# A change to a kernel

A Trainium2 kernel in raw Bass. Each change is traced through the code before it is run; then its result is given, and at the end why.

## The inputs

From the reference program:

~~~python
kernel_name = 'mk_gps_d1_gnn_r8_a39a78'
~~~

The reference program's inputs, by name, type and shape:

~~~text
x: float32 [6250, 256]
src: int32 [100000]
dst: int32 [100000]
L0_gnn_W: float32 [256, 256]
L0_gnn_conv_bias: float32 [256]
L0_gnn_ln_weight: float32 [256]
L0_gnn_ln_bias: float32 [256]
L0_gnn_prelu_a: float32 [1]
L0_mix_t: float32 [4]
L0_mix_w_qkv: float32 [256, 384]
L0_mix_mem_kv: float32 [2, 4, 32, 4]
L0_mix_w_out: float32 [128, 256]
L0_mix_b_out: float32 [256]
L0_mix_g_out: float32 [256]
L0_mix_g_pre: float32 [256]
L0_ffn_gamma: float32 [256]
L0_ffn_beta: float32 [256]
L0_ffn_Wr: float32 [256, 8]
L0_ffn_br: float32 [8]
L0_ffn_W1: float32 [8, 256, 512]
L0_ffn_b1: float32 [8, 512]
L0_ffn_W2: float32 [8, 512, 256]
L0_ffn_b2: float32 [8, 256]
~~~

## The kernel

This version passes the check below. Parts that the changes do not touch are left out, as marked.

~~~python
import concourse.bass as bass
from concourse import mybir
from contextlib import ExitStack
f32, i32, bf16, f16 = mybir.dt.float32, mybir.dt.int32, mybir.dt.bfloat16, mybir.dt.float16
ALU, ACT, AX = mybir.AluOpType, mybir.ActivationFunctionType, mybir.AxisListType
P = 128
N, E, D = 6250, 100000, 256
NX, HID, EPS = 8, 512, 1e-5
HEADS, DH, MEM = 4, 32, 4
KC = D // P
HC = HID // P
T = -(-N // P)
TAIL = N - (T - 1) * P
NP = T * P
GC = 4
GE = GC * P
NG = -(-E // GE)
GH = NG // 2
WIN = 96
# ... lines 20 to 32 stand in the diff
assert ACCW >= (N // WIN + 1) * WIN and ND < GH and NG == 2 * GH and NG == 4 * T and NC % (2 * OHC) == 0 and T % 4 == 1
PADNODE = 8191
SW = -(-N // WIN)
NTILE = (2 * N + NX * (P - 1)) // P
NSTEP = NTILE + 1
assert (NTILE - 1) % 4 == 0
IB = 7
NB = 7
assert 2 * T == 2 * NB * IB
ZS = 16
UN = 4
U = T // UN
W1ROW = KC * HID + HC
def build(nc, a_x, a_src, a_dst, a_gw, a_cb, a_lnw, a_lnb, a_pre, a_wqkv, a_mk, a_mv, a_wout, a_bout,
          a_gout, a_gpre, a_gamma, a_beta, a_wr, a_br, a_w1, a_w2, a_b2, a_out):
    table = nc.dram_tensor("table", (N, D), f32, kind="Internal").ap()
    outside = nc.dram_tensor("outside", (P, NC), f32, kind="Internal").ap()
    results = nc.dram_tensor("results", (2 * N + NTILE * P, D), f32, kind="Internal").ap()
    with ExitStack() as ctx:
        def sb(name, shape, dt=f32):
            return ctx.enter_context(nc.sbuf_tensor(name, shape, dt))
        def semaphore(phase, name):
            phase.append(nc.alloc_semaphore(name))
            return phase[-1]
        def over(phase):
            nc.clear_and_free_semaphores(phase)
            nc.all_engine_barrier()
        R1 = sb("R1", [P, T * D])
        R2 = sb("R2", [P, KC * NP])
        R3 = sb("R3", [P, KC * ACCW])
        RG = sb("RG", [P, 4 * W1ROW])
        x_all = R1[:, 0:T * D].rearrange("p (t f) -> p t f", f=D)
        zT = R2[:, :].rearrange("p (k n) -> p k n", k=KC)
        y_all = x_all
        o_all = x_all
        adj = [R1[:, b * T * P:(b + 1) * T * P].rearrange("p (j n) -> p j n", n=P) for b in range(2)]
        def o_tile(t):
            return zT[:, :, bass.ds(t * P, P)]
        def halved(ap):
            return ap.rearrange("p (k n) -> p k n", k=KC)
        acc = R3[:, :].rearrange("p (k n) -> p k n", k=KC)
        grows = RG[:, 0:16 * D].rearrange("p (s f) -> p s f", f=D)
        dstrel = sb("dstrel", [P, NG + 1, GC])
        dslow = R1[:, 0:NC].rearrange("p (g c) -> p g c", c=GC)
        gw = RG[:, 4 * D:6 * D].rearrange("p (k n) -> p k n", k=KC)
        cbias, lnw, lnb = (RG[:, k * D:(k + 1) * D] for k in (6, 7, 8))
        stats = RG[:, 9 * D:9 * D + 6 * T].rearrange("p (t s) -> p t s", s=6)
        mv = RG[:, 9 * D + 6 * T:9 * D + 8 * T].rearrange("p (t s) -> p t s", s=2)
        srci = sb("srci", [P, NG, GC], i32)
        idxb = sb("idxb", [P, GC], i32)
        base_i = sb("base_i", [1, NG], i32)
        off_i = sb("off_i", [1, GC, GH], i32)
        first_i = sb("first_i", [1, GH], i32)
        slo = sb("slo", [P, MD])
        iokey = sb("iokey", [P, T * DW], f16)
        ohk = sb("ohk", [P, 2, T * DW], bf16)
        ohs = sb("ohs", [P, 3, P], bf16)
        zrow = sb("zrow", [P, 3, ZC, D])
        vsl = sb("vsl", [P, 2, P + 1])
        flag_i = sb("flag_i", [1, 1], i32)
# ... lines 93 to 99 stand in the diff
        wqkv = sb("wqkv", [P, KC, 384])
        gpre = sb("gpre", [P, KC])
        gamma = sb("gamma", [P, KC])
        beta = sb("beta", [P, KC])
        wr = sb("wr", [P, KC, NX])
        wout = sb("wout", [P, D])
        cw = wout
        bout = sb("bout", [P, D])
        gout = sb("gout", [P, D])
        pre = sb("pre", [P, 1])
        brr = sb("brr", [P, NX])
        mk = sb("mk", [P, MEM])
        mvv = sb("mvv", [P, MEM])
        deg = sb("deg", [P, T])
        dinv = sb("dinv", [P, T])
        rstd = sb("rstd", [P, T])
        zs_s = sb("zs_s", [P, T])
        zs_b = sb("zs_b", [P, T])
        cq = sb("cq", [P, T])
        x1s = sb("x1s", [P, T])
        x1b = sb("x1b", [P, T])
        ssq = sb("ssq", [P, T])
        sa = sb("sa", [P, T])
        sc = sb("sc", [P, T])
        sd = sb("sd", [P, T])
        slot = sb("slot", [P, 4, D])
        slotb = sb("slotb", [P, 2, D])
        ksl = sb("ksl", [P, 2, P])
        esl = sb("esl", [P, 2, P])
        qsl = esl
        qtl = vsl[:, :, 0:P]
        small = sb("small", [P, 64])
        S_t = sb("S_t", [P, 2, GC, WIN])
        ps = [ctx.enter_context(nc.psum_tensor(f"ps{i}", [P, 512], f32)) for i in range(8)]
        def window(k):
            return ps[k][:, 0:KC * WIN].rearrange("p (h w) -> p h w", h=KC)
        class Chain:
            def __init__(self, eng, s, start=0):
                self.eng, self.s, self.n = eng, s, start
            def done(self, ins):
                self.n = self.n + 1
                ins.then_inc(self.s, 1)
                self.eng.wait_ge(self.s, self.n)
        dst_ld = R3[:, 0:1024].bitcast(i32).rearrange("p (h e) -> p h e", h=2)
        src_ld = R3[:, 1024:2048].bitcast(i32).rearrange("p (h e) -> p h e", h=2)
# ... lines 145 to 149 left out
        dTi = R3[:, 7000:7000 + NC].bitcast(i32)
        hiI = R3[:, 7800:7800 + NC].bitcast(i32)
        loI = R3[:, 8600:8600 + NC].bitcast(i32)
# ... lines 153 to 164 left out
        iwin_i = slotb[:, 1, 0:P].bitcast(i32)
        cols = sb("cols", [P, 16])
        least, cut, bad = (sb(name, [P, GC]) for name in ("least", "cut", "bad"))
        inblk = S_t[:, :, :, :].rearrange("p s c w -> p (s c w)")[:, 400:400 + P]
        isd = sb("isd", [P, 2])
        iokey_i = S_t[:, :, :, :].rearrange("p s c w -> p (s c w)").bitcast(i32)[:, 0:T * DW]
# ... lines 171 to 173 left out
        with nc.Block() as block:
# ... lines 175 to 229 left out
            def _(act):
# ... lines 231 to 252 left out
                def sums(t, u):
                    act.activation(slot[:, u, :], x_all[:, bass.ds(t, 1), :].rearrange("p a f -> p (a f)"),
                                   ACT.Copy, accum_out=total_x[:, bass.ds(t, 1)]).then_inc(sum_ok, 1)
                    act.wait_ge(sum_ok, t + 1)
                def squares(t, u):
                    act.activation(slot[:, u, :], x_all[:, bass.ds(t, 1), :].rearrange("p a f -> p (a f)"),
# ... lines 259 to 276 left out
                        act.wait_ge(tw[h], turn * 16)
                        act.wait_ge(zt_ps, q * 4 - 12)
                    for u in range(4):
                        act.activation(zslot[:, 4 * h + u, :],
                                       x_all[:, bass.ds(q * 4 + u, 1), :].rearrange("p a f -> p (a f)"),
                                       ACT.Identity, bias=zs_b[:, bass.ds(q * 4 + u, 1)],
                                       scale=zs_s[:, bass.ds(q * 4 + u, 1)]).then_inc(z_ok, 1)
                for h in range(4):
                    z_tiles(h, h, 0)
                with nc.scalar.Fori(1, T // ZS) as i:
                    for h in range(4):
                        z_tiles(i * 4 + h, h, i)
                act.wait_ge(tw[0], T // ZS * 16)
                act.wait_ge(zt_ps, T - ZS)
                act.activation(zslot[:, 0, :], x_all[:, T - 1, :], ACT.Identity, bias=zs_b[:, T - 1:T],
                               scale=zs_s[:, T - 1:T]).then_inc(z_ok, 1)
            @block.gpsimd
            def _(pool):
                n = 0
                def step(ins):
                    nonlocal n
                    n += 1
                    ins.then_inc(pl, 1)
                    pool.wait_ge(pl, n)
                step(nc.gpsimd.memset(ident[:, :], 0.0))
                step(nc.gpsimd.affine_select(out=ident[:, :], in_=ident[:, :], compare_op=ALU.not_equal, fill=1.0,
                                             base=0, pattern=[[-1, P]], channel_multiplier=1))
                pool.sem_inc(const, 1)
                step(nc.gpsimd.iota(iox[:, :, :], pattern=[[1, P], [0, OHC]], base=0, channel_multiplier=0,
                                    allow_small_or_imprecise_dtypes=True))
                step(nc.gpsimd.iota(iwin_i, pattern=[[1, P]], base=0, channel_multiplier=0))
                step(nc.gpsimd.tensor_copy(iwin[:, :], iwin_i))
                pool.sem_inc(const, 1)
                step(nc.gpsimd.memset(ones[:, :], 1.0))
                step(nc.gpsimd.affine_select(out=tri[:, :], in_=ones[:, :], compare_op=ALU.is_gt, fill=0.0,
                                             base=0, pattern=[[1, P]], channel_multiplier=-1))
                step(nc.gpsimd.affine_select(out=valid[:, :], in_=ones[:, 0:1], compare_op=ALU.is_gt, fill=0.0,
                                             base=TAIL, pattern=[[0, 1]], channel_multiplier=-1))
                step(nc.gpsimd.memset(inblk, 0.0))
                for a, b in DBLK:
                    step(nc.gpsimd.tensor_copy(inblk[:, a:b], ident[:, a:a + 1].to_broadcast([P, b - a])))
                step(nc.gpsimd.affine_select(out=isd[:, 0:1], in_=ones[:, 0:1], compare_op=ALU.is_gt, fill=0.0,
                                             base=ND, pattern=[[0, 1]], channel_multiplier=-1))
                step(nc.gpsimd.affine_select(out=isd[:, 1:2], in_=ones[:, 0:1], compare_op=ALU.is_ge, fill=float(WIN // DW),
                                             base=-ND, pattern=[[0, 1]], channel_multiplier=1))
# ... lines 322 to 330 stand in the diff
                nc.gpsimd.memset(acc[:, :, N:ACCW], 0.0).then_inc(pl, 1)
                def own_rows(t):
                    pool.wait_ge(zt_ok, t + 5)
                    nc.gpsimd.tensor_copy(acc[:, :, bass.ds(t * P, P)], zT[:, :, bass.ds(t * P, P)]).then_inc(pl, 1)
                with nc.gpsimd.Fori(0, U) as i:
                    for u in range(0, UN, 2):
                        own_rows(i * UN + u)
                pool.wait_ge(zt_ok, T + 4)
                nc.gpsimd.tensor_copy(acc[:, :, (T - 1) * P:N], zT[:, :, (T - 1) * P:N]).then_inc(pl, 1)
                pool.wait_ge(pl, n + 2 + U * UN // 2)
            @block.tensor
            def _(pe):
                pe.sem_inc(oh_free, 2)
                pe.sem_inc(zt_ok, 4)
                pe.wait_ge(const, 1)
                for n, arr in enumerate((dstf, relf, srcf)):
                    if n == 1:
                        pe.wait_ge(const, 3)
                        pe.wait_ge(least_ok, 1)
                        nc.tensor.matmul(ps[6][0:GH, 500:501], inblk[0:GH, 0:GH], least[0:GH, 0:1], start=True,
                                         stop=True).then_inc(first_ok, 1)
                    pe.wait_ge(rel_ok, n + 1)
                    for h in range(2):
                        for c in range(GC):
                            last = nc.tensor.transpose(ps[2 * n + h][:, c * GH:(c + 1) * GH],
                                                       arr[0:GH, h, c * P:(c + 1) * P], ident[0:GH, 0:GH])
                        last.then_inc(tr_ok, 1)
                pe.wait_ge(rel_ok, 4)
                for k in range(4):
                    nc.tensor.transpose(ps[6][0:1, k * GH:(k + 1) * GH], cols[0:GH, k:k + 1], ident[0:GH, 0:GH])
                pe.wait_ge(tr_ev, 1)
                for k in range(GC + 1):
                    last = nc.tensor.transpose(ps[0][0:1, k * GH:(k + 1) * GH], cols[0:GH, 4 + k:5 + k],
                                               ident[0:GH, 0:GH])
                last.then_inc(bt_ok, 1)
                pe.wait_ge(oh_ok, 1)
                nc.tensor.matmul(ps[7][:, 0:T], zeroB, zeroB[:, 0:T], start=True, stop=False)
                with nc.tensor.Fori(0, OHB // 2) as i:
                    for k in range(2):
                        pe.wait_ge(oh_ok, i * 2 + (k + 2))
                        for c in range(OHC):
                            last = nc.tensor.matmul(ps[7][:, 0:T], ohlo[k][:, :, c], ohhi[k][:, :, c],
                                                    start=False, stop=False)
                        last.then_inc(oh_free, 1)
                nc.tensor.matmul(ps[7][:, 0:T], zeroB, zeroB[:, 0:T], start=False, stop=True).then_inc(deg_ok, 1)
# ... lines 376 to 387 left out
            def _(v):
# ... lines 389 to 395 left out
                h = slice(0, GH)
# ... lines 397 to 456 left out
                def rsqrt3(outs):
# ... lines 458 to 463 left out
                    for k, out in enumerate(outs):
                        piece = slice(k * T, (k + 1) * T)
# ... lines 466 to 478 left out
                rsqrt3((rstd[:, :], cq[:, :], dinv[:, :]))
                ch.done(nc.vector.tensor_tensor(zs_s[:, :], rstd[:, :], dinv[:, :], ALU.mult))
                ch.done(nc.vector.tensor_tensor(zs_b[:, :], negmean, zs_s[:, :], ALU.mult))
                v.sem_inc(aff_ok, 1)
                ch.done(nc.vector.tensor_tensor(sc[:, :], deg[:, :], dinv[:, :], ALU.mult))
                ch.done(nc.vector.scalar_tensor_tensor(cq[:, :], cq[:, :], float(D) ** 0.5, sc[:, :], ALU.mult,
                                                       ALU.mult))
                ch.done(nc.vector.tensor_scalar(x1s[:, :], rstd[:, :], 1.0, None, ALU.add))
                ch.done(nc.vector.tensor_tensor(x1b[:, :], negmean, rstd[:, :], ALU.mult))
                v.wait_ge(const, 4)
                ch.done(nc.vector.tensor_scalar(negbig[:, :], valid[:, :], 1e30, -1e30, ALU.mult, ALU.add))
                v.wait_ge(w_in, 16 * 12)
                for k in range(KC):
                    ch.done(nc.vector.tensor_scalar(wqkv[:, k, :], wqkv[:, k, :], gpre[:, k:k + 1], None, ALU.mult))
                v.wait_ge(slow_out, 16)
                def keep(t, u):
                    v.wait_ge(zt_ps, t + 1)
                    nc.vector.tensor_copy(zT[:, :, bass.ds(t * P, P)],
                                          ps[u][:, 0:D].rearrange("p (k n) -> p k n", k=KC)).then_inc(zt_ok, 1)
                with nc.vector.Fori(0, U) as i:
                    for u in range(UN):
                        if u % 2 == 1:
                            v.wait_ge(zt_ps, i * UN + (u + 1))
                            nc.vector.tensor_copy(acc[:, :, bass.ds((i * UN + u) * P, P)],
                                                  ps[u][:, 0:D].rearrange("p (k n) -> p k n", k=KC))
                        keep(i * UN + u, u)
                keep(T - 1, 0)
        over(phase)
        rs = cq
        negM = small[:, 1:2]
        mrow = slotb[:, 0, 0:P]
        emk = small[:, 4:4 + MEM]
        emT = sb("emT", [MEM, P])
        mvT = sb("mvT", [MEM, P + 1])
        cn = slotb[:, 0, P:2 * P]
        cnT = slotb[:, 1, 0:P]
        key = dstrel[:, 0:ND, :].rearrange("p g c -> p (g c)")
        zero16 = slotb[:, 1, P:2 * P].bitcast(bf16)
        spare = slot[:, 2:4, :].rearrange("p s f -> p (s f)")
        hotk = [ohk[:, 0, :], ohk[:, 1, :], spare[:, 0:196].bitcast(bf16), spare[:, 196:392].bitcast(bf16)]
        hots = [ohs[:, 0, :], ohs[:, 1, :], ohs[:, 2, :], spare[:, 392:392 + P // 2].bitcast(bf16)]
        xring = [slot[:, 0, :], slot[:, 1, :], slotb[:, 0, :]]
        XR = len(xring)
        junk = slotb[:, 1, 0:P].bitcast(bf16)
        psK = [ps[2], ps[3]]
        psD = ps[4]
# ... lines 525 to 536 stand in the diff
            return range(n * (q - lo) // (hi - lo), n * (q - lo + 1) // (hi - lo))
        def chunks(q):
            for (g0, g1), lo, hi in zip(DBLK, BUILT, BUILT[1:]):
                for m in share(q, lo, hi, (g1 - g0) * GC):
                    yield g0 * GC + m
        def products(q):
            for b in range(NDB):
                for j in share(q, USED[b], USED[b + 1], T):
                    yield b, j
        def block_of(m):
            return next(b for b, (g0, g1) in enumerate(DBLK) if m < g1 * GC)
        phase = []
        with nc.Block() as block:
            got = [semaphore(phase, f"a_rows{k}") for k in range(16)]
            pe_done = semaphore(phase, "a_group_multiplied")
            s_ok = semaphore(phase, "a_onehots")
            acc_ok = semaphore(phase, "a_group_added")
            key_ok = semaphore(phase, "a_chunk_onehots")
            cnt_ps = semaphore(phase, "a_chunk_counted")
            cnt_ok = semaphore(phase, "a_chunk_added")
            clear = semaphore(phase, "a_counts_cleared")
            z_in = [semaphore(phase, f"a_z_rows{k}") for k in range(3)]
            z_used = semaphore(phase, "a_z_rows_used")
            blk_ps = semaphore(phase, "a_block_multiplied")
            blk_ok = semaphore(phase, "a_block_added")
            k_ps = semaphore(phase, "a_keys_psum")
            k_max = semaphore(phase, "a_keys_max")
            kv_ps = semaphore(phase, "a_kv_psum")
            v_ok = semaphore(phase, "a_values_copied")
            ks_ok = semaphore(phase, "a_keys_less_max")
            ex_ok = semaphore(phase, "a_keys_exp")
            cx_ok = semaphore(phase, "a_context_added")
            m_ok = semaphore(phase, "a_max_ready")
            mem_ok = semaphore(phase, "a_memory_exp")
            mid_pe = semaphore(phase, "a_setup_products")
            mid_dve = semaphore(phase, "a_setup_vector")
            q_ps = semaphore(phase, "a_q_psum")
            q_top = semaphore(phase, "a_q_max")
            q_sub = semaphore(phase, "a_q_less_max")
            q_exp = semaphore(phase, "a_q_exp")
            q_sum = semaphore(phase, "a_q_sum")
            q_inv = semaphore(phase, "a_q_sum_inverse")
            q_n = semaphore(phase, "a_q_normed")
            qt_ps = semaphore(phase, "a_qT_psum")
            qt_ok = semaphore(phase, "a_qT_copied")
            o_ps = semaphore(phase, "a_o_psum")
            o_ok = semaphore(phase, "a_o_ready")
            sq_ok = semaphore(phase, "a_o_squared")
            xs_in = [semaphore(phase, f"a_x{k}") for k in range(XR)]
            xb_ok = semaphore(phase, "a_x_plus_norm")
            on_ok = semaphore(phase, "a_attention_normed")
            res_ok = semaphore(phase, "a_residual_summed")
            root_in = semaphore(phase, "a_root_in")
            root_ok = semaphore(phase, "a_root_done")
            dv = semaphore(phase, "a_dve_order")
            zero_ok = semaphore(phase, "a_zero_ready")
            late = semaphore(phase, "a_late_weights_in")
            @block.sync
            def _(sp):
                def z_rows(b, zc):
                    i = b * NZC + zc
                    if i >= 3:
                        sp.wait_ge(z_used, i - 2)
                    lo, n = zc * ZC, min(ZC, T - zc * ZC)
                    if lo + n < T:
                        sp.dma_start(zrow[:, i % 3, 0:n, :], table[lo * P:(lo + n) * P, :]
                                     .rearrange("(t p) f -> p t f", p=P)).then_inc(z_in[i % 3], 16)
                    else:
                        sp.dma_start(zrow[0:TAIL, i % 3, 0, :], table[lo * P:N, :]).then_inc(z_in[i % 3], 16)
                def x_tile(t):
                    if t >= XR:
                        sp.wait_ge(res_ok, t - XR + 1)
                    if t < T - 1:
                        sp.dma_start(xring[t % XR], a_x[t * P:(t + 1) * P, :]).then_inc(xs_in[t % XR], 16)
                    else:
                        sp.dma_start(xring[t % XR][0:TAIL, :], a_x[t * P:N, :]).then_inc(xs_in[t % XR], 16)
                for q in range(-2, GQ - 2):
                    for b, j in products(q + 2):
                        if j % ZC == 0:
                            z_rows(b, j // ZC)
                    for t in share(q + 2, D0, D1, T):
                        x_tile(t)
                sp.wait_ge(pe_done, GQ - 2)
                sp.dma_start(gw, a_gw.rearrange("(k p) n -> p k n", p=P)).then_inc(late, 16)
                sp.dma_start(cbias, a_cb.unsqueeze(0).to_broadcast([P, D])).then_inc(late, 16)
                sp.dma_start(lnw, a_lnw.unsqueeze(0).to_broadcast([P, D])).then_inc(late, 16)
                sp.wait_ge(pe_done, GQ - 1)
                sp.dma_start(lnb, a_lnb.unsqueeze(0).to_broadcast([P, D])).then_inc(late, 16)
                sp.wait_ge(late, 16 * 4)
            @block.gpsimd
            def _(pool):
                for q in range(GQ):
# ... lines 629 to 635 stand in the diff
                        ).then_inc(got[s], 16)
            @block.tensor
            def _(pe):
                def aggregate(q):
                    pe.wait_ge(s_ok, q + 1)
                    if q >= 2:
# ... lines 642 to 648 stand in the diff
                                                    S_t[:, q % 2, c, :], start=c == 0, stop=c == GC - 1)
                    last.then_inc(pe_done, 1)
                def count(m):
                    pe.wait_ge(key_ok, m + 1)
                    if m >= 2:
                        pe.wait_ge(cnt_ok, m - 1)
                    nc.tensor.matmul(psK[m % 2][:, 0:T * DW], hots[m % 4], hotk[m % 4], start=True,
                                     stop=True).then_inc(cnt_ps, 1)
                def product(b, j):
                    i, s = b * NZC + j // ZC, j % ZC
                    if s == 0:
                        pe.wait_ge(z_in[i % 3], i // 3 * 16 + 16)
                    if j == 0:
                        pe.wait_ge(cnt_ok, DBLK[b][1] * GC)
                        if b > 0:
                            pe.wait_ge(blk_ok, b)
                        else:
                            pe.wait_ge(zero_ok, 1)
                        nc.tensor.matmul(psD[:, 0:D], zero16[:, 0:P], zero16, start=True, stop=False)
                    n = P if j < T - 1 else TAIL
                    for h in range(KC):
                        last = nc.tensor.matmul(psD[:, h * P:(h + 1) * P], zrow[0:n, i % 3, s, h * P:(h + 1) * P],
                                                adj[b % 2][0:n, j, :], start=False, stop=False)
                    if s == ZC - 1 or j == T - 1:
                        last.then_inc(z_used, 1)
                    if j == T - 1:
                        nc.tensor.matmul(psD[:, 0:D], zero16[:, 0:P], zero16, start=False,
                                         stop=True).then_inc(blk_ps, 1)
                def keys(t):
                    if t >= 2:
                        pe.wait_ge(k_max, t - 1)
                    for k in range(KC):
                        last = nc.tensor.matmul(psA[t % 2][:, 0:P], zT[:, k, t * P:(t + 1) * P], wqkv[:, k, P:2 * P],
                                                start=k == 0, stop=k == KC - 1)
                    last.then_inc(k_ps, 1)
                def keys_values(t):
                    if t >= 2:
                        pe.wait_ge(ks_ok, t - 1)
                        pe.wait_ge(v_ok, t - 1)
                    for k in range(KC):
                        last = nc.tensor.matmul(psA[t % 2], zT[:, k, t * P:(t + 1) * P], wqkv[:, k, P:3 * P],
                                                start=k == 0, stop=k == KC - 1)
                    last.then_inc(kv_ps, 1)
                def context(t):
                    pe.wait_ge(ex_ok, t + 1)
# ... lines 694 to 703 left out
                def flip(t):
# ... lines 705 to 707 left out
                    nc.tensor.transpose(psT, ksl[:, t % 2, :], ident[:, :]).then_inc(qt_ps, 1)
# ... lines 709 to 713 left out
                def attention(q):
                    for t in share(q, A0, A1, T):
                        keys(t)
                    if q == A1:
                        pe.wait_ge(mid_dve, 1)
                        nc.tensor.transpose(psC[:, 0:P], cn, ident[:, :]).then_inc(mid_pe, 1)
                    if q == A1 + 1:
                        pe.wait_ge(mid_dve, 2)
                        nc.tensor.matmul(psA[1][:, 0:P], ones[:, :], cn, start=True, stop=True).then_inc(mid_pe, 1)
# ... lines 723 to 725 left out
                    if q == C0:
# ... lines 727 to 729 left out
                    for s in share(q, C0, C1, T + 1):
# ... lines 731 to 734 left out
                    if q == C1 + 1:
                        pe.wait_ge(mid_dve, 4)
                        nc.tensor.transpose(psT, cn, ident[:, :]).then_inc(mid_pe, 1)
                    if q == C1 + 2:
# ... lines 739 to 741 left out
                    for s in share(q, B0, B1, T + 3):
# ... lines 743 to 748 left out
                for q in range(GQ):
# ... lines 750 to 758 left out
            def _(act):
# ... lines 760 to 771 left out
                def keys_exp(t):
                    act.activation(esl[:, t % 2, :], ksl[:, t % 2, :], ACT.Exp).then_inc(ex_ok, 1)
# ... lines 774 to 792 left out
                for q in range(GQ):
# ... lines 794 to 796 left out
                    if q == A1:
                        act.wait_ge(m_ok, 1)
                        act.activation(emk, mk[:, :], ACT.Exp, bias=negM).then_inc(mem_ok, 1)
                    for s in share(q, C0, C1, T + 1):
# ... lines 801 to 803 left out
                    for s in share(q, B0, B1, T + 3):
# ... lines 805 to 810 left out
                    if q == B1:
# ... lines 812 to 814 left out
                    for t in share(q, D0, D1, T):
                        x_plus_norm(t)
            @block.vector
            def _(v):
                ch = Chain(v, dv)
                def onehots(q):
                    if q >= 2:
                        v.wait_ge(pe_done, q - 1)
                    nc.vector.tensor_tensor(
                        S_t[:, q % 2, :, :], dstrel[:, ND + q, :].unsqueeze(2).to_broadcast([P, GC, WIN]),
# ... lines 825 to 834 left out
                def add_block(b, groups):
                    at = nc.vector.value_load(first_i[0:1, DBLK[b][0]:DBLK[b][0] + 1], min_val=0, max_val=N - 1)
# ... lines 837 to 846 left out
                def chunk_add(m):
# ... lines 848 to 852 left out
                    if m == DBLK[b][0] * GC:
# ... lines 854 to 857 left out
                def keys_max(t):
                    v.wait_ge(k_ps, t + 1)
                    scale = cq[:, t:t + 1]
                    if t == 0:
                        nc.vector.tensor_scalar(cn, psA[0][:, 0:P], scale, None, ALU.mult).then_inc(k_max, 1)
# ... lines 863 to 865 left out
                    nc.vector.scalar_tensor_tensor(cn[0:n, :], psA[t % 2][0:n, 0:P], scale[0:n, :], cn[0:n, :], ALU.mult,
                                                   ALU.max).then_inc(k_max, 1)
                def keys_less_max(t):
# ... lines 869 to 871 left out
                    nc.vector.scalar_tensor_tensor(ksl[:, t % 2, :], psA[t % 2][:, 0:P], cq[:, t:t + 1], mrow, ALU.mult,
                                                   ALU.subtract).then_inc(ks_ok, 1)
                def heads(ap):
                    return ap.rearrange("p (h d) -> p h d", h=HEADS)
# ... lines 876 to 882 left out
                def query_less_max(t):
                    v.wait_ge(q_top, t + 1)
                    nc.vector.tensor_tensor(heads(qsl[:, t % 2, :]), heads(psQ),
                                            top(t).unsqueeze(2).to_broadcast([P, HEADS, DH]),
# ... lines 887 to 890 left out
                def query_inverse(t):
                    v.wait_ge(q_sum, t + 1)
                    nc.vector.reciprocal(tot(t), tot(t)).then_inc(q_inv, 1)
                def query_norm(t):
                    v.wait_ge(q_inv, t + 1)
                    if t >= 2:
                        v.wait_ge(qt_ps, t - 1)
                    nc.vector.tensor_tensor(heads(ksl[:, t % 2, :]), heads(qsl[:, t % 2, :]),
                                            tot(t).unsqueeze(2).to_broadcast([P, HEADS, DH]), ALU.mult).then_inc(q_n, 1)
                def out_row(t):
                    v.wait_ge(o_ps, t + 1)
                    nc.vector.tensor_tensor(o_tile(t), halved(psO), halved(bout[:, :]), ALU.add).then_inc(o_ok, 1)
                def attention_norm(t):
                    nc.vector.scalar_tensor_tensor(o_tile(t), o_tile(t), rs[:, t:t + 1], halved(gout[:, :]), ALU.mult,
                                                   ALU.mult).then_inc(on_ok, 1)
                def residual(t):
                    v.wait_ge(xb_ok, t + 1)
                    v.wait_ge(on_ok, t + 1)
                    nc.vector.tensor_tensor(o_tile(t), o_tile(t), halved(xring[t % XR]), ALU.add).then_inc(res_ok, 1)
                def attention(q):
                    for t in share(q, A0, A1, T):
                        keys_max(t)
                    if q == A1:
                        v.wait_ge(k_max, T)
                        v.sem_inc(mid_dve, 1)
                        v.wait_ge(mid_pe, 1)
                        ch.done(nc.vector.tensor_reduce(small[:, 0:1], psC[:, 0:P], AX.X, ALU.max))
                        ch.done(nc.vector.tensor_reduce(small[:, 2:3], mk[:, :], AX.X, ALU.max))
                        ch.done(nc.vector.tensor_tensor(small[:, 0:1], small[:, 0:1], small[:, 2:3], ALU.max))
                        ch.done(nc.vector.tensor_scalar(negM, small[:, 0:1], -1.0, None, ALU.mult))
                        v.sem_inc(m_ok, 1)
                        ch.done(nc.vector.tensor_scalar(cn, ident[:, :], small[:, 0:1], None, ALU.mult))
                        v.sem_inc(mid_dve, 1)
                    if q == A1 + 1:
                        v.wait_ge(mid_pe, 2)
                        ch.done(nc.vector.tensor_copy(mrow, psA[1][:, 0:P]))
                        v.wait_ge(mid_pe, 3)
                        ch.done(nc.vector.tensor_copy(emT[:, :], psA[0][0:MEM, 0:P]))
                        ch.done(nc.vector.tensor_copy(mvT[:, 0:P], psA[0][0:MEM, P:2 * P]))
                        v.sem_inc(mid_dve, 1)
                    for s in share(q, C0, C1, T + 1):
                        if s < T:
                            keys_less_max(s)
                    if q == C1:
                        v.wait_ge(cx_ok, T)
# ... lines 936 to 942 stand in the diff
                        ch.done(nc.vector.tensor_copy(cnT, psT))
                        v.sem_inc(mid_dve, 1)
                    if q == C1 + 2:
                        v.wait_ge(mid_pe, 5)
                        ch.done(nc.vector.tensor_copy(cw[:, :], psO))
                        v.sem_inc(mid_dve, 1)
                    for s in share(q, B0, B1, T + 3):
                        if s < T:
                            query_max(s)
                        if 0 <= s - 1 < T:
                            query_sum(s - 1)
                        if s < T:
                            query_less_max(s)
                        if 0 <= s - 1 < T:
                            query_inverse(s - 1)
                        if 0 <= s - 3 < T:
                            out_row(s - 3)
                        if 0 <= s - 1 < T:
                            query_norm(s - 1)
                    if q == B1:
                        v.wait_ge(sq_ok, T)
                        ch.done(nc.vector.tensor_scalar(sc[:, :], ssq[:, :], 1e-24, None, ALU.max))
                        v.sem_inc(root_in, 1)
                    if q == B1 + 1:
                        v.wait_ge(root_ok, 1)
                        ch.done(nc.vector.reciprocal(rs[:, :], sa[:, :]))
                        ch.done(nc.vector.tensor_tensor(sd[:, :], rs[:, :], rs[:, :], ALU.mult))
                        ch.done(nc.vector.tensor_tensor(sd[:, :], sd[:, :], sc[:, :], ALU.mult))
                        ch.done(nc.vector.tensor_scalar(sd[:, :], sd[:, :], -0.5, 1.5, ALU.mult, ALU.add))
                        ch.done(nc.vector.scalar_tensor_tensor(rs[:, :], rs[:, :], float(D) ** 0.5, sd[:, :], ALU.mult,
                                                               ALU.mult))
                    for t in share(q, D0, D1, T):
                        attention_norm(t)
                        if t >= 1:
                            residual(t - 1)
                    if q == GQ - 1:
                        residual(T - 1)
                nc.vector.memset(zero16, 0.0).then_inc(zero_ok, 1)
                nc.vector.memset(vsl[:, :, P:P + 1], 1.0)
# ... lines 982 to 993 stand in the diff
                ch.done(nc.vector.tensor_scalar(key, key, -1.0, None, ALU.add))
                for m in range(3):
                    chunk_onehots(m)
                blocks = 0
                for q in range(GQ):
                    if q >= 1:
                        add(q - 1, blocks)
                    if q in USED[1:]:
                        add_block(blocks, q)
                        blocks += 1
                    if q + 1 < GQ:
                        onehots(q + 1)
                    for m in chunks(q):
                        chunk_add(m)
                        if m + 3 < MD:
                            chunk_onehots(m + 3)
                    attention(q)
                add(GQ - 1, blocks)
        over(phase)
        phase = []
        with nc.Block() as block:
            rows_in = [semaphore(phase, f"s_rows{k}") for k in range(GC)]
            idx_ok = semaphore(phase, "s_indices")
            turns = semaphore(phase, "s_turns")
            hot_ok = semaphore(phase, "s_onehots")
            prod_ok = semaphore(phase, "s_products")
            sum_ok = semaphore(phase, "s_added")
            dv = semaphore(phase, "s_dve_order")
            slow_in = semaphore(phase, "s_outside_in")
            dcur = small[:, 16:16 + GC]
            @block.sync
            def _(sp):
                flag = nc.sync.value_load(flag_i[0:1, 0:1], min_val=0, max_val=1)
                with nc.sync.If(flag > 0):
                    sp.dma_start(dslow.rearrange("p g c -> p (g c)"), outside).then_inc(slow_in, 16)
                    sp.wait_ge(slow_in, 16)
            @block.gpsimd
            def _(pool):
                flag = nc.gpsimd.value_load(flag_i[0:1, 0:1], min_val=0, max_val=1)
                with nc.gpsimd.If(flag > 0):
                    with nc.gpsimd.Fori(0, NG) as g:
                        pool.wait_ge(sum_ok, g * SW + 1)
                        nc.gpsimd.tensor_copy(idxb[:, :], srci[:, bass.ds(g, 1), :].rearrange("p g c -> p (g c)"))\
                            .then_inc(idx_ok, 1)
                        pool.wait_ge(idx_ok, g + 1)
# ... lines 1039 to 1047 left out
            def _(pe):
                flag = nc.tensor.value_load(flag_i[0:1, 0:1], min_val=0, max_val=1)
                with nc.tensor.If(flag > 0):
                    with nc.tensor.Fori(0, NG) as g:
# ... lines 1052 to 1056 left out
                        with nc.tensor.Fori(0, SW) as w:
                            pe.wait_ge(hot_ok, g * SW + w + 1)
                            for h in range(KC):
                                for c in range(GC):
                                    last = nc.tensor.matmul(window(2)[:, h, :], grows[:, c, h * P:(h + 1) * P],
                                                            S_t[:, 0, c, :], start=c == 0, stop=c == GC - 1)
                            last.then_inc(prod_ok, 1)
            @block.vector
            def _(v):
                v.sem_inc(sum_ok, 1)
                flag = nc.vector.value_load(flag_i[0:1, 0:1], min_val=0, max_val=1)
                with nc.vector.If(flag > 0):
                    v.wait_ge(slow_in, 16)
                    with nc.vector.Fori(0, NG) as g:
# ... lines 1071 to 1074 left out
                        with nc.vector.Fori(0, SW) as w:
                            nc.vector.tensor_tensor(S_t[:, 0, :, :], dcur.unsqueeze(2).to_broadcast([P, GC, WIN]),
# ... lines 1077 to 1086 left out
        aw, bw, a1 = slot[:, 2, :], slot[:, 3, :], small[:, 20:21]
# ... lines 1088 to 1106 left out
        pos_i, part_i = (rt[:, 600 + 100 * k:600 + 100 * k + 2 * T].bitcast(i32) for k in range(2))
# ... lines 1108 to 1110 left out
        held_i = rt[:, 1120:1120 + NTILE].bitcast(i32)
        tl_i = rt[:, 1230:1230 + NX].bitcast(i32)
        flat = S_t[:, :, :, :].rearrange("p s c w -> p (s c w)")
        ints = flat.bitcast(i32)
# ... lines 1115 to 1134 left out
        with nc.Block() as block:
# ... lines 1136 to 1141 left out
            part = semaphore(phase, "r_partial_sums")
# ... lines 1143 to 1203 left out
            def _(pe):
# ... lines 1205 to 1221 left out
                for n in range(2):
                    pe.wait_ge(part, n + 1)
# ... lines 1224 to 1241 left out
                def logits(t):
                    pe.wait_ge(f_ok, t + 1)
                    for k in range(KC):
                        last = nc.tensor.matmul(psL[:, t * NX:(t + 1) * NX], slot[:, 2 + t % 2, k * P:(k + 1) * P],
# ... lines 1246 to 1276 left out
            def _(act):
                act.wait_ge(root_in, 1)
                act.activation(small[:, 30:31], small[:, 31:32], ACT.Sqrt).then_inc(root_ok, 1)
                def negative(t):
# ... lines 1281 to 1283 left out
                    act.activation(slotb[:, t % 2, :], slot[:, t % 2, :], ACT.Relu, scale=-1.0).then_inc(ng_ok, 1)
                def flipped(t):
# ... lines 1286 to 1288 left out
                    act.activation(slot[:, 2 + t % 2, :], psF[t % 2][:, 0:D], ACT.Copy).then_inc(f_ok, 1)
# ... lines 1290 to 1322 left out
            def _(pool):
# ... lines 1324 to 1333 left out
                def residual(t):
                    pool.wait_ge(v_ok, t + 1)
                    nc.gpsimd.tensor_tensor(o_tile(t), o_tile(t), halved(slot[:, t % 2, :]), ALU.add).then_inc(xa_ok, 1)
# ... lines 1337 to 1349 left out
            def _(v):
# ... lines 1351 to 1382 left out
                v.sem_inc(part, 1)
# ... lines 1384 to 1396 left out
                v.sem_inc(part, 1)
# ... lines 1398 to 1415 left out
                def shifted(t):
# ... lines 1417 to 1420 left out
                    nc.vector.scalar_tensor_tensor(slot[:, t % 2, :], psW[t % 2][:, 0:D], dinv[:, t:t + 1], bx, ALU.mult,
# ... lines 1422 to 1517 left out
                def place(r):
                    if r >= 2:
                        v.wait_ge(pl_free, r - 1)
                    here = slice(r * OHC, (r + 1) * OHC)
                    wide, tall = [P, NTILE, OHC], [P, P, OHC]
                    nc.vector.tensor_tensor(hi1[r % 2], hi16[:, here].unsqueeze(1).to_broadcast(wide), iox16[:, 0:NTILE, :],
# ... lines 1524 to 1526 left out
                    nc.vector.tensor_tensor(hv1[r % 2][:, NTILE:2 * NTILE, :], hi1[r % 2],
                                            tcol[:, here].unsqueeze(1).to_broadcast(wide), ALU.mult).then_inc(pl_tile, 1)
# ... lines 1529 to 1727 left out
def kernel(x, src, dst, L0_gnn_W, L0_gnn_conv_bias, L0_gnn_ln_weight, L0_gnn_ln_bias, L0_gnn_prelu_a, L0_mix_t,
# ... lines 1729 to 1735 left out
    memory = np.asarray(L0_mix_mem_kv).reshape(2, HEADS * DH, MEM)
# ... lines 1737 to 1756 left out
~~~

## The check

Each version is built for the chip and then run in the instruction-level simulator with its race detector on. The run must end, and the outputs must be finite and agree with the reference within bounds. A version can fail by a data race, a semaphore race, a deadlock, NaN or inf, wrong values, a read of memory that it has not written, or a refusal by the build. The simulator fills memory that was never written with NaN and refuses most reads of bytes that still belong to an earlier tile.

## Change 1, to the kernel above

~~~diff
--- before.py
+++ after.py
@@ -20,13 +20,14 @@
 NC = NG * GC
 OHC = 14
 OHB = NC // OHC
-DBLK = ((0, 27), (27, 38), (38, 46), (46, 53), (53, 59))
+DBLK = ((0, 27), (27, 38), (38, 46), (46, 53), (53, 59), (59, 65), (65, 70))
 ND = DBLK[-1][1]
 NDB = len(DBLK)
 DW = 8
 DLIM = P - DW
 MD = ND * GC
 GQ = NG - ND
+FIRST = (1 - GQ) % 4
 ZC = 2
 NZC = -(-T // ZC)
 ACCW = N + P
@@ -93,7 +94,6 @@
         ident = sb("ident", [P, P])
         ones = sb("ones", [P, P])
         tri = sb("tri", [P, P])
-        bmask = sb("bmask", [P, P])
         iwin = sb("iwin", [P, P])
         valid = sb("valid", [P, 1])
         negbig = sb("negbig", [P, 1])
@@ -322,9 +322,6 @@
                 pool.sem_inc(const, 1)
                 step(nc.gpsimd.iota(iokey_i, pattern=[[1, T * DW]], base=0, channel_multiplier=0))
                 step(nc.gpsimd.tensor_copy(iokey[:, :], iokey_i))
-                step(nc.gpsimd.memset(bmask[:, :], 0.0))
-                for h in range(HEADS):
-                    step(nc.gpsimd.memset(bmask[h * DH:(h + 1) * DH, h * DH:(h + 1) * DH], 1.0))
                 pool.sem_inc(const, 1)
                 pool.wait_ge(deg_ok, 1)
                 pool.wait_ge(slow_out, 16)
@@ -525,12 +522,12 @@
         psA = [ps[5][:, 0:D], ps[6][:, 0:D]]
         psQ, psT, psO = ps[5][:, 0:P], ps[6][:, 0:P], ps[7][:, 0:D]
         psC = ps[7]
-        A0, A1 = 0, 25
-        C0, C1 = 27, 62
-        B0, B1 = 64, 112
-        D0, D1 = 114, GQ
-        BUILT = (0, 45, 67, 89, 108, 123)
-        USED = (45, 67, 89, 108, 123, GQ - 1)
+        A0, A1 = 0, 23
+        C0, C1 = 25, 45
+        B0, B1 = 48, 98
+        D0, D1 = 100, GQ
+        BUILT = (0, 45, 63, 76, 88, 98, 108, 116)
+        USED = (45, 63, 76, 88, 98, 108, 116, GQ - 1)
         def share(q, lo, hi, n):
             if not lo <= q < hi:
                 return range(0)
@@ -629,7 +626,7 @@
                     if q >= 4:
                         pool.wait_ge(pe_done, q - 3)
                     for c in range(GC):
-                        s = 4 * (q % 4) + c
+                        s = 4 * ((q + FIRST) % 4) + c
                         nc.gpsimd.indirect_dma_start(
                             out=grows[:, s, :], out_offset=None, in_=table,
                             in_offset=bass.IndirectOffsetOnAxis(ap=srci[:, ND + q, c:c + 1], axis=0),
@@ -642,7 +639,7 @@
                         pe.wait_ge(acc_ok, q - 1)
                     for h in range(KC):
                         for c in range(GC):
-                            s = 4 * (q % 4) + c
+                            s = 4 * ((q + FIRST) % 4) + c
                             if h == 0:
                                 pe.wait_ge(got[s], (q // 4) * 16 + 16)
                             last = nc.tensor.matmul(window(q % 2)[:, h, :], grows[:, s, h * P:(h + 1) * P],
@@ -936,7 +933,13 @@
                         ch.done(nc.vector.reciprocal(small[:, 3:4], psC[:, P:P + 1]))
                         ch.done(nc.vector.tensor_scalar(cn, psC[:, 0:P], small[:, 3:4], float(DH) ** -0.5, ALU.mult,
                                                         ALU.mult))
-                        ch.done(nc.vector.tensor_tensor(cn, cn, bmask[:, :], ALU.mult))
+                        for h in range(HEADS):
+                            mine = slice(h * DH, (h + 1) * DH)
+                            if h > 0:
+                                last = nc.vector.memset(cn[mine, 0:h * DH], 0.0)
+                            if h < HEADS - 1:
+                                last = nc.vector.memset(cn[mine, (h + 1) * DH:P], 0.0)
+                        ch.done(last)
                         v.sem_inc(mid_dve, 1)
                     if q == C1 + 1:
                         v.wait_ge(mid_pe, 4)
@@ -982,12 +985,13 @@
                 nc.vector.memset(mvT[:, P:P + 1], 1.0)
                 onehots(0)
                 node = srci[:, 0:ND, :].rearrange("p g c -> p (g c)")
-                part, high = slot[:, 0, 0:MD].bitcast(i32), slot[:, 1, 0:MD]
+                wide = slot[:, :, :].rearrange("p s f -> p (s f)")
+                part, high = wide[:, 0:MD].bitcast(i32), wide[:, 2 * D:2 * D + MD]
                 ch.done(nc.vector.tensor_scalar(part, node, P - 1, None, ALU.bitwise_and))
                 ch.done(nc.vector.tensor_copy(slo[:, :], part))
                 ch.done(nc.vector.tensor_scalar(part, node, 7, None, ALU.arith_shift_right))
                 ch.done(nc.vector.tensor_copy(high, part))
-                near = ksl[:, :, :].rearrange("p s f -> p (s f)")[:, 0:MD]
+                near = S_t[:, 1, :, :].rearrange("p c w -> p (c w)")[:, 0:MD]
                 ch.done(nc.vector.tensor_scalar(near, key, float(DW), None, ALU.is_lt))
                 ch.done(nc.vector.scalar_tensor_tensor(key, high, float(DW), key, ALU.mult, ALU.add))
                 ch.done(nc.vector.scalar_tensor_tensor(key, key, 1.0, near, ALU.add, ALU.mult))
~~~

### Trace

1. The hunks, in order.
 - Constants: `DBLK` goes from 5 to 7 blocks. T=49, NG=196, GH=98, NC=784 stay; ND goes 59→70, MD 236→280, GQ 137→126. `FIRST=(1-126)%4=3` is new.
 - The `bmask` tensor goes (512 bytes a partition), and with it its five `step` memsets on the Pool queue.
 - Schedule: A 0–23, C 25–45, B 48–98, D 100–126; `BUILT` and `USED` get 8 entries each.
 - Gather slots in `grows` become `4*((q+FIRST)%4)+c`, on Pool and on PE.
 - The mask multiply on `cn` becomes six vector memsets.
 - `part` and `high` move within `slot`; `near` moves from `ksl` to `S_t[:, 1]`.

2. Constants. The assert needs ND < GH: 70 < 98 holds, and the other terms do not use ND. `slo` grows by 44 floats, 176 bytes, against 512 freed. `iokey_i` covers S_t floats 0:392 and `inblk` 400:528, unchanged; the fill loop `for a, b in DBLK` writes inblk columns up to 70. Space cannot be the failure.

3. Can the new blocks give wrong counts because an edge lies beyond the 128-node block or the 8-node chunk? `near` turns keys not below DW into -1, and `outside`, `flag_i` and the last aggregation phase provide a route for rejected edges. How `cut`, `bad` and the flag are computed is left out, as are the inputs. The printed lines show no constant tied to five blocks, and `first_i` and `off_i` have GH=98 columns. No fault is shown; some uncertainty stays.

4. Removed Pool steps. `step` keeps its own n, and the later `pool.wait_ge(pl, n + 2 + U * UN // 2)` uses that n. `pool.sem_inc(const, 1)` after the block remains, so `v.wait_ge(const, 4)` still fills. The only printed reader of bmask is replaced. Closed.

5. Gather slots. q=0 takes slots 12–15, q=1 slots 0–3, q=2 slots 4–7, q=3 slots 8–11, q=4 slots 12–15 again. Each slot group still recurs every 4 q, so PE's `(q // 4) * 16 + 16` fits: slot 0 is filled at q=1,5,…,125, and at q=125 the wait is 31*16+16=512, its 32nd fill. Pool waits `pe_done >= q-3`, which covers group q-4, the last reader of that slot.

6. Do the late loads hit live slots? `gw`, `cbias`, `lnw` fill rows 4–7 after `pe_done` 124, meaning groups 0..123 done. Group 122 is at (125%4)=1, slots 4–7; group 123 at 2, slots 8–11; group 124 at 3, slots 12–15; group 125 at 0, slots 0–3. Rows 4–7 are free. `lnb` fills row 8 after 125. FIRST is exactly what makes this hold; without it group 125 would sit at slots 4–7.

7. Lists. `zip(DBLK, BUILT, BUILT[1:])` is 7 pairs; `USED[b+1]` for b=6 is USED[7]=125. `q in USED[1:]` fires at 63, 76, 88, 98, 108, 116, 125, seven times, all below GQ. Block b is built before USED[b]=BUILT[b+1], so `pe.wait_ge(cnt_ok, DBLK[b][1]*GC)` needs, for b=0, 108 chunks added by vector q=44, and for b=6, 280 by q=115. Block b+2 reuses `adj[b % 2]` from BUILT[b+2]=USED[b+1], after the products of b. The producer of `clear` is left out. `add_block(6)` at q=125 follows products in 116..124.

8. Phase density: can a q hold a cycle? Keys are 49 over 23 q, so some q has three: `keys(t+2)` on PE waits `k_max >= t+1`, made by vector's `keys_max(t)` in the same q. Vector reaches attention(q) only after `chunk_add` for chunks(q), which needs PE's `count`. The PE loop body is left out. However, in the passing version at q=A1=25 PE's attention waits `mid_dve` 1, which vector raises in its own attention(25), behind the chunk adds of q=25 (block 0 is built 0..44). That version could not end unless PE issued the counts before attention. So three per q cannot hang there. The C phase, 50 over 20 q, has the same kind of wait through `ks_ok`; the Act lines for `v_ok` and `ex_ok` are partly left out.

9. Phase borders. A1+1=24 < C0=25. C1, C1+1, C1+2 = 45, 46, 47, before B0=48. B1+1=99, where `rs` is finished, precedes D0=100. `v.wait_ge(cx_ok, T)` at q=45 follows contexts of q≤44, so esl and vsl are free before B reuses them as qsl and qtl.

10. x tiles. The first three `x_tile` DMAs have no res_ok wait, and the third overwrites slotb[:, 0], holding `mrow` and `cn`. At Q=100 products are j=9..13 of block 4; the row pair for j=12 is i=106 and waits `z_used` 104, so PE has finished i=103 (j=6,7), issued at q=99. PE's in-order path there passed `s_ok` for q=98, raised after vector's attention(47). Both old users are finished. D holds at most two tiles a q, so `x_tile(t)` waits residual(t-3), issued with norm(t-2) at Q-1 or before; rows for Q-1 are already requested. No cycle.

11. The memsets. `cn` is finished by `ch.done` beforehand. For h=0: columns 32:128 of partitions 0–31; h=1: 0:32 and 64:128; h=2: 0:64 and 96:128; h=3: 0:96 of partitions 96–127. This zeroes exactly the off-diagonal blocks. Only the last increments `dv`; may PE transpose `cn` while an earlier memset is in flight? The Trainium skill (VectorE page) models a Vector instruction whose output starts in another quadrant than the last output as held until every earlier one has finished. The last memset starts in quadrant 3 after quadrant 2, so its completion covers all. The order closes the question.

12. Scratch. `part` is wide[0:280], `high` wide[512:792], disjoint in 1024. `high` overlaps `spare`, home of hotk[2] and hotk[3], but its last read is in a `ch.done` before `chunk_onehots(0..2)`. `part` now runs 24 floats into slot 1, an x tile first loaded much later. `near` needs 280 and S_t[:, 1] has 384; ksl had only 256. `onehots(0)` writes S_t[:, 0], and `onehots(1)` comes in the q loop after near's last read. PE reads S_t[:, 1] only after s_ok 2. Each write is waited for before its read.

13. Weighing. No fault emerges. The riskiest access is the late load of `gw`, `cbias` and `lnw` into rows 4–7, closed by `s = 4 * ((q + FIRST) % 4) + c`, which places groups 124 and 125 elsewhere. What remains is the unprinted clearing and edge-rejection code. The forecast is a pass.

Verdict before the run: it passes the check (chance of passing: 84 in 100).

### Result

The version passed the check. It also gave the right result on a Trainium2 chip.

## Why change 1 passed

A near version failed with a data race:

~~~text
RaceCondition: Single-core race (core 0)
WRITE(RG) without proper synchronization with prior op READ(RG) which is PE instruction #3347, but this WRITE is only synchronized with PE instructions through #3327. The current op is SDMA packets on HWDGE queue of SP (qSPDynamicHW) engines 0,1,2,3,4,5,6,7,8,9,10,11,12,13,14,15 (#252 on engine 0).
Prior Instruction I-7636 :  PE Matmult wait:S[a_rows4]>=512 out=[dt.float32@ps1_set:[[512, 128], [1, 96]]] in=[dt.float32@S_t_set+384:[[768, 128], [1, 96]], dt.float32@RG_set+1024:[[4112, 128], [1, 128]]] start_tensor_calc=True stop_tensor_calc=False tile_size=(128, 128) tile_position=(0, 0) 
[cut]
~~~

From that version to this one:

~~~diff
--- before.py
+++ after.py
@@ -28,4 +28,5 @@
 MD = ND * GC
 GQ = NG - ND
+FIRST = (1 - GQ) % 4
 ZC = 2
 NZC = -(-T // ZC)
@@ -626,5 +627,5 @@
                         pool.wait_ge(pe_done, q - 3)
                     for c in range(GC):
-                        s = 4 * (q % 4) + c
+                        s = 4 * ((q + FIRST) % 4) + c
                         nc.gpsimd.indirect_dma_start(
                             out=grows[:, s, :], out_offset=None, in_=table,
@@ -639,5 +640,5 @@
                     for h in range(KC):
                         for c in range(GC):
-                            s = 4 * (q % 4) + c
+                            s = 4 * ((q + FIRST) % 4) + c
                             if h == 0:
                                 pe.wait_ge(got[s], (q // 4) * 16 + 16)
~~~

The easiest place to break was the late reload of `RG`. After `sp.wait_ge(pe_done, GQ - 2)`, that is 124, the queue writes `gw`, `cbias` and `lnw` into rows 4 to 7 and row 8 follows after 125. `pe_done` 124 means groups 0 to 123 are multiplied; groups 124 and 125 may still be read.

With GQ = 126 and the old `s = 4 * (q % 4) + c`, group 124 sits in slots 0–3 and group 125 in slots 4–7, under the reload. The near version's message fits: the prior read is a PE matmul that waits `a_rows4` at 512, and (q // 4) * 16 + 16 = 512 with q % 4 = 1 gives q = 125. Its operand at `RG_set+1024` is row 4 (4 * 256), and the SP-queue write is ordered only through an earlier PE instruction.

`FIRST = (1 - GQ) % 4` is 3, so `s = 4 * ((q + FIRST) % 4) + c` puts group 125 in slots 0–3, group 124 in 12–15 and group 123 in 8–11. Group 122, in 4–7, is covered by 124; row 8 belongs to group 123, also covered. The rule comes from the code's own waits; the message confirms the pair.

The trace in hindsight. The forecast was right. Step 6 decided it, and it even named the near version's fault: "without it group 125 would sit at slots 4–7". Recounted, that is 125 % 4 = 1, slots 4–7, as the message shows.

Steps 3, 7 and 8 leaned on left-out lines: edge rejection, the producer of `clear`, and the PE loop body with some of the Act lines. The pass settles these for the simulator's inputs, and the chip run gave the right result too.

To carry over. When a change alters the number of groups in a ring of slots, recompute which slots the last groups occupy and compare them with any later load into that memory whose wait covers only some of those groups.
